# A change to a kernel

A Trainium2 kernel in raw Bass. Each change is traced through the code before it is run; then its result is given, and at the end why.

## The inputs

From the reference program:

~~~python
kernel_name = 'mk_adaln_d1_jaxref_r8_570c22'
~~~

The reference program's inputs, by name, type and shape:

~~~text
L0_attn_x: float32 [8, 512, 128]
L0_attn_Wq: float32 [128, 128]
L0_attn_Wkv: float32 [256, 128]
L0_attn_Wo: float32 [128, 128]
L0_ffn_Wqkv: float32 [6, 128, 3072]
L0_ffn_q_scale: float32 [6, 64]
L0_ffn_k_scale: float32 [6, 64]
L0_ffn_Wo: float32 [6, 1024, 128]
L0_ffn_ln_g: float32 [6, 128]
L0_ffn_ln_b: float32 [6, 128]
L0_ffn_W1: float32 [6, 128, 682]
L0_ffn_b1: float32 [6, 682]
L0_ffn_W2: float32 [6, 341, 128]
L0_ffn_b2: float32 [6, 128]
L0_c: float32 [8, 128]
L0_wmod: float32 [128, 768]
~~~

## The kernel

This version passes the check below. Parts that the changes do not touch are left out, as marked.

~~~python
from contextlib import ExitStack
import numpy as np
import concourse.bass as bass
from concourse import mybir
ALU = mybir.AluOpType
ACT = mybir.ActivationFunctionType
AX = mybir.AxisListType
F32 = mybir.dt.float32
F32R = mybir.dt.float32r
P = 128
BATCH, N, DIM = 8, 512, 128
TILES = N // P
XW = N + 1
DEPTH, HEADS, DH, WIN = 6, 16, 64, 32
INNER = HEADS * DH
IC = INNER // P
WPT = P // WIN
HID = int(DIM * 4 * 2 / 3)
HC = -(-HID // P)
NBANKS, BANK = 8, 512
H_BANKS = ((0, 1), (6, 7), (2, 3))
PASSES = ((0, 0), (0, 1), (1, 0))
LN_EPS = 1e-5
NORM_FLOOR = 1e-24
SS_SCALE = 2.0 ** 24
RN_SHIFT = 12.0 * float(np.log(2.0))
EXP_LN_SET = "natural_log_exp_and_others"
MASKED = -3.0e38
C_IDENT, C_MEAN, C_MASK, C_CAUSAL = 0, P, 2 * P, 2 * P + 4 * WIN
C_ROT = C_CAUSAL + P
C_HEAD = C_ROT + TILES * 2 * 2 * DH
C_LOW = C_HEAD + 4
C_SHIFT = C_LOW + 2
C_THREE = C_SHIFT + 1
C_ONE = C_THREE + 2 * HEADS
C_END = C_ONE + 1
# ... lines 37 to 51 left out
    base = ((half + np.float32(0.4 * DH)) / np.float32(1.4 * DH)).astype(np.float64)
# ... lines 53 to 82 left out
def local_stack(nc, w, LAYERS, const_sb, xT, x_done, w_split, tables):
    NU = LAYERS * BATCH
    ident, ones_mean, mask, rn_shift, three = (
        const_sb[k] for k in ("ident", "ones_mean", "mask", "rn_shift", "three"))
    def alive(u, d):
        return not isinstance(u, int) or 0 <= u + d < NU
    def tiles_done(u, d, t):
        return u * TILES + (TILES * d + t + 1)
    def units_done(u, d, per=1, index=0):
        return u * per + (per * d + index + 1)
    def batch_of(u, d):
        return (u + d) % BATCH if isinstance(u, int) else (u + (d % BATCH)) % BATCH
    def layer_of(u, d):
        return (u + d) // BATCH if isinstance(u, int) else (u + d) // BATCH
    def column(tensor, rows, layer, c=None):
        rows = slice(0, rows) if isinstance(rows, int) else rows
        if isinstance(layer, int):
            return tensor[rows, layer:layer + 1] if c is None else tensor[rows, layer, c:c + 1]
        if c is None:
            return tensor[rows, bass.ds(layer, 1)]
        return tensor[rows, bass.ds(layer, 1), c:c + 1].rearrange("p a c -> p (a c)")
    LOW, HIGH = slice(0, DH), slice(DH, P)
    def columns_of(b, first, width, rows=slice(0, P)):
        if isinstance(b, int):
            return xT[rows, b * XW + first:b * XW + first + width]
        return xT[rows, bass.ds(b * XW + first, width)]
    def halves_done(u, d, half):
        return u * 2 + (2 * d + half + 1)
    def spread_count(u, d, t):
        return u * 256 + (256 * d + 128 * (t // 2 + 1))
    def carry_count(u, d, t):
        per = 64 if t % 2 else 32
        return u * per + (per * d + 32 * ((t + 1) // 2))
    def cols_of(a):
        return slice(a * INNER, (a + 1) * INNER)
    def heads_of(a):
        return slice(a * HEADS, (a + 1) * HEADS)
    with ExitStack() as ctx:
        def sb(name, shape, dtype=F32):
            return ctx.enter_context(nc.sbuf_tensor("st_" + name, shape, dtype))
        def sem(name):
            return ctx.enter_context(nc.semaphore("st_" + name))
# ... lines 125 to 145 left out
        den = sb("den", [P, 2, 2, HEADS])
# ... lines 147 to 154 left out
        ps = ctx.enter_context(nc.psum_tensor("st_ps", [P, NBANKS * BANK], F32))
# ... lines 156 to 160 left out
        KINDS = ("q", "k", "z", "v", "tq", "tk", "pt", "sim", "o", "m1", "m2", "h", "y", "ot")
        PER_UNIT = {k: {"m1": 1, "m2": 1, "h": HC, "y": 1}.get(k, TILES) for k in KINDS}
        ready = {k: sem(k + "_ready") for k in KINDS}
        qk_ready = [ready["q"], ready["k"]]
        taken = {k: sem(k + "_taken") for k in KINDS if k not in ("q", "k")}
        squared, rot_read, rot_done, normed = (
            [sem(f"{k}_{a}") for a in "qk"] for k in ("squared", "rot_read", "rot_done", "normed"))
        ss_sum, ss_ready, rn_ready, rn_final = (sem(k) for k in ("ss_sum", "ss_ready", "rn_ready", "rn_final"))
        xs_high, xs_ready = sem("xs_high"), sem("xs_ready")
        max_ready, shifted, exp_ready, den_ready = sem("max_ready"), sem("shifted"), sem("exp_ready"), sem("den_ready")
        ff_squared, ff_rstd, ff_xn = sem("ff_squared"), sem("ff_rstd"), sem("ff_xn")
        gelu_ready = sem("gelu_ready")
        ff_gain, ff_newton, pool_own = sem("ff_gain"), sem("ff_newton"), sem("pool_own")
        def jobs_of(t):
            def tile(kind, back, *banks):
                d, tt = divmod(t - back, TILES)
                return (kind, d, tt), banks
            feed = {3: [(("m1", -1, 0), (7,))], 0: [(("m2", -2, 0), (7,))], 1: [], 2: [(("y", -2, 0), (7,))]}[t]
            hidden = [(("h", -2, j), H_BANKS[j]) for j in range(HC)] if t == 1 else []
            return [tile("q", 0, 0, 1), tile("tq", 1, 2, 3), tile("k", 0, 4, 5), tile("tk", 1, 6, 7),
                    tile("v", 0, 2, 3), tile("ot", 3, 0, 1), tile("pt", 2, 6, 7), tile("sim", 1, 2, 3), *feed,
                    tile("z", 3, 6), tile("o", 2, 4, 5), *hidden]
        JOBS = [job for t in range(TILES) for job, _ in jobs_of(t)]
        BANKS = [banks for t in range(TILES) for _, banks in jobs_of(t)]
        STARTS = [sum(len(jobs_of(i)) for i in range(t)) for t in range(TILES)]
        FIRST_BANK = {job: banks[0] for job, banks in zip(JOBS, BANKS)}
        def slot_of(kind, d, index):
            first = FIRST_BANK[(kind, d, index)] * BANK
            return ps[:, first:min(first + INNER, NBANKS * BANK)]
# ... lines 190 to 206 left out
        def loop(eng, unit):
            unit(0)
            unit(1)
            with eng.Fori(2, NU - 1) as u:
                unit(u)
            unit(NU - 1)
            unit(NU)
            unit(NU + 1)
        with nc.Block() as block:
            @block.sync
            def _(sp):
                for dst, src in ((ln_g, "ln_g"), (ln_b, "ln_b"), (b1[:, :, :].rearrange("p l c -> p (l c)"), "b1"), (b2, "b2")):
                    sp.dma_start(dst[:, :], w[src]).then_inc(small_in, 16)
                def load_wqkv(layer, kind):
                    a = "qkv".index(kind)
                    src = w_split[layer * 3 + a, :, :] if isinstance(layer, int) \
                        else w_split[bass.ds(layer * 3 + a, 1), :, :].rearrange("l p n -> p (l n)")
                    sp.dma_start(wqkv[:, a, :, :].bitcast(F32).rearrange("p a n -> p (a n)"), src)\
                      .then_inc(wqkv_in[kind], 16)
                def one(name, layer):
                    return w[name][layer, :, :] if isinstance(layer, int) else w[name][bass.ds(layer, 1), :, :]
                def load_wo(layer):
                    src = one("wo", layer)
                    src = src.rearrange("(c p) n -> p c n", p=P) if isinstance(layer, int) else src.rearrange("l (c p) n -> p (l c) n", p=P)
                    sp.dma_start(wo[:, :, :], src).then_inc(wo_in, 16)
                def load_w12(layer):
                    a = one("w1", layer)
                    sp.dma_start(w1[:, :], a if isinstance(layer, int) else a.rearrange("l p n -> p (l n)")).then_inc(w12_in, 16)
                    b = one("w2", layer)
                    b = b if isinstance(layer, int) else b.rearrange("l p n -> (l p) n")
                    full = HID // P
                    sp.dma_start(w2[:, 0:full, :], b[0:full * P, :].rearrange("(c p) n -> p c n", p=P)).then_inc(w12_in, 16)
                    sp.dma_start(w2[0:HID - full * P, full, :], b[full * P:HID, :]).then_inc(w12_in, 16)
                def load_table(layer, t):
                    src = tables[layer, :, t, :] if isinstance(layer, int) \
                        else tables[bass.ds(layer, 1), :, t, :].rearrange("l p n -> p (l n)")
                    sp.dma_start(rot[:, t, :, :].rearrange("p a d -> p (a d)"), src).then_inc(rot_in[t], 16)
                def spread_v(u, t):
                    par = t % 2
                    sp.wait_ge(taken["v"], tiles_done(u, 0, t))
                    sp.wait_ge(ready["o"], tiles_done(u, 0, t))
                    for a in range(2) if t else ():
                        cols = slice(a * INNER // 2, (a + 1) * INNER // 2)
# ... lines 250 to 259 left out
                def unit(u, layer=None, what=None):
                    for t in range(TILES):
                        if what == "wo" and t == 2:
                            sp.wait_ge(ready["z"], tiles_done(u, -1, TILES - 1))
                            sp.wait_ge(small_in, 64)
                            load_wo(layer)
# ... lines 266 to 269 left out
                        if what == "wqkv" and t == TILES - 1:
                            for kind in "qk":
                                sp.wait_ge(ready[kind], tiles_done(u, 0, t))
                                load_wqkv(layer + 1, kind)
                        spread_v(u, t)
                        if what == "wqkv":
                            sp.wait_ge(rot_read[1], tiles_done(u, 0, t))
                            load_table(layer + 1, t)
                    if what == "wqkv":
                        load_wqkv(layer + 1, "v")
                def layer_loads(layer, first, last):
                    u0 = layer * BATCH
                    unit(u0, layer, None if first else "wo")
                    unit(u0 + 1, layer, None if first else "w12")
                    with sp.Fori(2, BATCH - 1) as b:
                        unit(u0 + b)
                    unit(u0 + (BATCH - 1), layer, None if last else "wqkv")
# ... lines 287 to 298 left out
            def _(pe):
                pe.wait_ge(zeroed, 2)
                pe.sem_inc(ready["o"], 2)
                def unit(u):
                    for t in range(TILES):
                        at = STARTS[t]
                        for i, ((kind, d, index), _) in enumerate(jobs_of(t)):
# ... lines 306 to 325 left out
                            elif kind == "z":
                                pe.wait_ge(taken["ot"], tiles_done(u, d, index))
                                pe.wait_ge(wo_in, layer_of(u, d) * 16 + 16)
                                for c in range(IC):
                                    last = pe.matmul(out[:, 0:P], wo[:, c, :], oT[:, c * P:(c + 1) * P],
                                                     start=(c == 0), stop=(c == IC - 1))
                            elif kind in ("tq", "tk"):
                                pe.wait_ge(normed[kind == "tk"], tiles_done(u, d, index))
                                src = qk_rot[:, (kind == "tk") * INNER:(1 + (kind == "tk")) * INNER]
                                for c in range(IC):
                                    last = pe.transpose(out[:, c * P:(c + 1) * P], src[:, c * P:(c + 1) * P], ident)
                            elif kind == "pt":
                                pe.wait_ge(exp_ready, tiles_done(u, d, index))
                                for c in range(IC):
                                    last = pe.transpose(out[:, c * P:(c + 1) * P], s[:, par, c * P:(c + 1) * P], ident)
                            elif kind == "sim":
                                pe.wait_ge(taken["tk"], tiles_done(u, d, index))
                                pe.wait_ge(taken["tq"], tiles_done(u, d, index))
                                for c in range(IC):
                                    for g in range(WPT):
# ... lines 346 to 350 left out
                            elif kind == "o":
                                pe.wait_ge(taken["pt"], tiles_done(u, d, index))
                                pe.wait_ge(vbd_in[par], spread_count(u, d, index))
                                if index:
                                    pe.wait_ge(carry_in[par], carry_count(u, d, index))
                                for c in range(IC):
                                    for g in range(WPT):
                                        last = pe.matmul(
                                            out[g * WIN:(g + 1) * WIN, c * P:(c + 1) * P],
                                            probT[:, c * P + g * WIN:c * P + (g + 1) * WIN],
                                            v_bd[:, par, g, :, c * DH:(c + 1) * DH], start=True, stop=True)
                            elif kind == "ot":
                                pe.wait_ge(taken["o"], tiles_done(u, d, index))
                                for c in range(IC):
                                    last = pe.transpose(out[:, c * P:(c + 1) * P], o[:, c * P:(c + 1) * P], ident)
                            elif kind == "m1":
                                pe.wait_ge(taken["z"], tiles_done(u, d, TILES - 1))
                                last = pe.matmul(out[:, 0:N], ones_mean, columns_of(batch_of(u, d), 0, N),
                                                 start=True, stop=True)
                            elif kind == "m2":
                                pe.wait_ge(ff_squared, units_done(u, d))
                                last = pe.matmul(out[:, 0:N], ones_mean, xc2[:, :], start=True, stop=True)
                            elif kind == "h":
                                rows = min(P, HID - index * P)
                                if index == 0:
# ... lines 376 to 390 left out
            def _(act):
# ... lines 392 to 394 left out
                def round_half(u, d, half):
                    if half == 0:
                        act.wait_ge(x_done, units_done(u, d))
                    if alive(u, d - 1):
                        act.wait_ge(ready["v"], tiles_done(u, d - 1, 2 * half + 1))
                    cols = slice(half * 2 * P, (half + 1) * 2 * P)
                    act.activation(xs[:, 0, cols], columns_of(batch_of(u, d), half * 2 * P, 2 * P), ACT.Copy)\
                       .then_inc(xs_high, 1)
                round_half(0, 0, 0)
                round_half(0, 0, 1)
                def unit(u):
                    for t in range(TILES):
                        n = tiles_done(u, 0, t)
                        start = isinstance(u, int)
                        def square(a):
                            act.wait_ge(qk_ready[a], n)
                            if not (start and n < 2):
                                act.wait_ge(rot_done[a], n - 1)
                            act.activation(qk_sq[:, cols_of(a)], slot_of("qk"[a], 0, t), ACT.Square).then_inc(squared[a], 1)
                        def reciprocal_norm():
                            act.wait_ge(ss_ready, n)
                            if not (start and n < 3):
                                act.wait_ge(normed[1], n - 2)
                            r = rn[:, t % 2, :]
                            act.activation(r, ss[:, t % 2, :], ACT.Ln, scale=SS_SCALE).then_inc(rn_ready, 1)
                            act.wait_ge(rn_ready, 2 * n - 1)
                            act.activation(r, r, ACT.Exp, bias=rn_shift, scale=-0.5).then_inc(rn_ready, 1)
                        d1, t1 = divmod(t - 1, TILES)
                        d2, t2 = divmod(t - 2, TILES)
                        d3, t3 = divmod(t - 3, TILES)
                        if alive(u, 0):
                            square(0)
                        if alive(u, d1):
                            act.wait_ge(ready["tq"], n - 1)
                            if not (start and n < 4):
                                act.wait_ge(ready["sim"], n - 3)
                            act.activation(qT[:, t1 % 2, :], slot_of("tq", d1, t1), ACT.Copy).then_inc(taken["tq"], 1)
                        if alive(u, 0):
                            square(1)
                        if alive(u, d1):
                            act.wait_ge(ready["tk"], n - 1)
                            src = slot_of("tk", d1, t1).rearrange("p (c n) -> p c n", n=P)
                            for a in range(2):
# ... lines 438 to 440 left out
                        if alive(u, d2):
                            act.wait_ge(shifted, n - 2)
                            act.activation(s[:, t2 % 2, :], s[:, t2 % 2, :], ACT.Exp).then_inc(exp_ready, 1)
                        if alive(u, 0):
                            par = t % 2
# ... lines 446 to 448 left out
                            if not (start and n < 3):
                                act.wait_ge(vbd_in[par], spread_count(u, d2, t2))
                            act.activation(v_tok[:, par, :], slot_of("v", 0, t), ACT.Copy).then_inc(taken["v"], 1)
                        if t == 2 and alive(u, 1):
                            round_half(u, 1, 0)
                        if t == 0 and alive(u, 0) and alive(u, -1):
                            round_half(u, 0, 1)
                        if alive(u, d3):
                            act.wait_ge(ready["ot"], n - 3)
                            if not (start and n < 5):
                                act.wait_ge(ready["z"], n - 4)
                            act.activation(oT[:, :], slot_of("ot", d3, t3), ACT.Copy).then_inc(taken["ot"], 1)
                        if alive(u, d2):
                            act.wait_ge(ready["pt"], n - 2)
                            if not (start and n < 4):
                                act.wait_ge(ready["o"], n - 1)
                            act.activation(probT[:, :], slot_of("pt", d2, t2), ACT.Copy).then_inc(taken["pt"], 1)
                        if alive(u, 0):
                            reciprocal_norm()
# ... lines 468 to 491 left out
            def _(dve):
# ... lines 493 to 497 left out
                def remainder_half(u, d, half):
                    dve.wait_ge(xs_high, halves_done(u, d, half))
                    cols = slice(half * 2 * P, (half + 1) * 2 * P)
                    dve.tensor_tensor(xs[:, 1, cols], columns_of(batch_of(u, d), half * 2 * P, 2 * P),
                                      xs[:, 0, cols].bitcast(F32), ALU.subtract).then_inc(xs_ready, 1)
                remainder_half(0, 0, 0)
                remainder_half(0, 0, 1)
                def unit(u):
                    start = isinstance(u, int)
                    for t in range(TILES):
                        n = tiles_done(u, 0, t)
                        d2, t2 = divmod(t - 2, TILES)
                        if t == 1 and alive(u, -2):
                            dve.wait_ge(ff_rstd, units_done(u, -2, 2, 1))
                            dve.scalar_tensor_tensor(xc[:, :], xc[:, :], column(ln_g, P, layer_of(u, -2)), rstd[:, :],
                                                     ALU.mult, ALU.mult).then_inc(ff_gain, 1)
                        def rotate(a):
                            par, cols, heads = t % 2, cols_of(a), heads_of(a)
                            dve.wait_ge(squared[a], n)
                            if a == 0:
                                dve.wait_ge(rot_in[t], layer_of(u, 0) * 16 + 16)
                            if not (start and n < 3):
                                dve.wait_ge(normed[a], n - 2)
                            dve.tensor_reduce(nt[:, 2 + par, heads], qk_sq[:, cols].rearrange("p (h d) -> p h d", d=DH),
                                              AX.X, ALU.add).then_inc(ss_sum, 1)
                            if not (start and n < 2):
                                dve.wait_ge(ready[("tq", "tk")[a]], n - 1)
                            dve.tensor_tensor(
                                qk_rot[:, cols].rearrange("p (h d) -> p h d", d=DH),
                                slot_of("qk"[a], 0, t).rearrange("p (h d) -> p h d", d=DH),
                                rot[:, t, 0, a * DH:(a + 1) * DH].unsqueeze(1).to_broadcast([P, HEADS, DH]), ALU.mult)
                            dve.wait_ge(ss_sum, 2 * n - 1 + a)
                            if a == 1:
                                dve.tensor_scalar(ss[:, par, :], nt[:, 2 + par, :], NORM_FLOOR, None, ALU.max)\
                                   .then_inc(ss_ready, 1)
                            src = slot_of("qk"[a], 0, t).rearrange("p (h g d) -> p h g d", h=HEADS, g=2)
                            dst = qk_sq[:, cols].rearrange("p (h g d) -> p h g d", h=HEADS, g=2)
                            for g in range(2):
                                sines = rot[:, t, 1, a * DH + g * (DH // 2):a * DH + (g + 1) * (DH // 2)]
                                last = dve.tensor_tensor(dst[:, :, g, :], src[:, :, 1 - g, :],
                                                         sines.unsqueeze(1).to_broadcast([P, HEADS, DH // 2]), ALU.mult)
                            last.then_inc(rot_read[a], 1)
# ... lines 540 to 578 left out
                            dve.wait_ge(ff_newton, units_done(u, -2, 4, 3))
                            dve.tensor_scalar(xc[:, :], xc[:, :], 0.5, column(ln_b, P, layer_of(u, -2)), ALU.mult,
                                              ALU.add).then_inc(ff_xn, 1)
                        d3, t3 = divmod(t - 3, TILES)
                        if alive(u, d3):
                            dve.wait_ge(ready["z"], n - 3)
                            for rows, first in ((LOW, 0), (HIGH, 1)):
                                x = columns_of(batch_of(u, d3), t3 * P + first, P, rows)
                                last = dve.tensor_tensor(x, slot_of("z", d3, t3)[rows, 0:P], x, ALU.add)
                            last.then_inc(taken["z"], 1)
                        if alive(u, d2):
                            dve.wait_ge(exp_ready, n - 2)
                            dve.tensor_reduce(den[:, t2 % 2, 0, :], s[:, t2 % 2, :].rearrange("p (h k) -> p h k", h=HEADS),
                                              AX.X, ALU.add).then_inc(den_ready, 1)
                            dve.wait_ge(den_ready, 2 * (n - 2) - 1)
                            dve.reciprocal(den[:, t2 % 2, 1, :], den[:, t2 % 2, 0, :]).then_inc(den_ready, 1)
                        if alive(u, d2):
                            dve.wait_ge(ready["o"], n)
                            dve.wait_ge(den_ready, 2 * (n - 2))
                            if not (start and n < 4):
                                dve.wait_ge(ready["ot"], n - 3)
                            dve.tensor_tensor(
                                o[:, :].rearrange("p (h d) -> p h d", h=HEADS),
                                slot_of("o", d2, t2).rearrange("p (h d) -> p h d", h=HEADS),
                                den[:, t2 % 2, 1, :].unsqueeze(2).to_broadcast([P, HEADS, DH]),
                                ALU.mult).then_inc(taken["o"], 1)
                        if t == 1 and alive(u, -2):
                            for j in range(HC):
                                rows = min(P, HID - j * P)
                                dve.wait_ge(gelu_ready, units_done(u, -2, HC, j))
                                dve.scalar_tensor_tensor(hid[0:rows, j, :], slot_of("h", -2, j)[0:rows, 0:N],
                                                         column(b1, rows, layer_of(u, -2), j), hid[0:rows, j, :],
                                                         ALU.add, ALU.mult).then_inc(taken["h"], 1)
                loop(dve, unit)
            @block.gpsimd
            def _(pool):
                pool.wait_ge(small_in, 64)
                def unit(u):
                    start = isinstance(u, int)
                    for t in range(TILES):
                        n = tiles_done(u, 0, t)
                        par = t % 2
                        def rotate(a):
                            cols = cols_of(a)
                            pool.wait_ge(rot_read[a], n)
                            pool.tensor_tensor(qk_rot[:, cols], qk_rot[:, cols], qk_sq[:, cols], ALU.add).then_inc(rot_done[a], 1)
                        def reciprocal_norms():
                            pool.wait_ge(rn_ready, 2 * n)
                            r, q, w_ = (x[:, par, :] for x in (rn, ss, nt))
                            chain = 3 * n - 3
                            pool.tensor_tensor(w_, r, r, ALU.mult).then_inc(pool_own, 1)
                            pool.wait_ge(pool_own, chain + 1)
                            pool.tensor_tensor(w_, w_, q, ALU.mult).then_inc(pool_own, 1)
                            pool.wait_ge(pool_own, chain + 2)
                            pool.tensor_tensor(w_, three[:, :], w_, ALU.subtract).then_inc(pool_own, 1)
                            pool.wait_ge(pool_own, chain + 3)
                            pool.tensor_tensor(r, r, w_, ALU.mult).then_inc(rn_final, 1)
                        def normalise(a):
                            view = qk_rot[:, cols_of(a)].rearrange("p (h d) -> p h d", d=DH)
                            pool.wait_ge(rn_final, n)
                            pool.wait_ge(rot_done[a], n)
                            pool.tensor_tensor(view, view, rn[:, par, heads_of(a)].unsqueeze(2).to_broadcast([P, HEADS, DH]),
                                               ALU.mult).then_inc(normed[a], 1)
                        if t == 1 and alive(u, -2):
                            chain = units_done(u, -2, 4, 0)
                            pool.wait_ge(ff_rstd, units_done(u, -2, 2, 1))
                            pool.tensor_tensor(xc2[:, :], rstd[:, :], rstd[:, :], ALU.mult).then_inc(ff_newton, 1)
                            pool.wait_ge(ff_newton, chain)
                            pool.tensor_tensor(xc2[:, :], xc2[:, :], var[:, :], ALU.mult).then_inc(ff_newton, 1)
                            pool.wait_ge(ff_newton, chain + 1)
                            pool.tensor_tensor(xc2[:, :], three[:, 0:1].to_broadcast([P, N]), xc2[:, :], ALU.subtract)\
                                .then_inc(ff_newton, 1)
                            pool.wait_ge(ff_newton, chain + 2)
                            pool.wait_ge(ff_gain, units_done(u, -2))
                            pool.tensor_tensor(xc[:, :], xc[:, :], xc2[:, :], ALU.mult).then_inc(ff_newton, 1)
                        if alive(u, 0):
                            rotate(0)
                            rotate(1)
                            reciprocal_norms()
                            normalise(0)
                            normalise(1)
                        d, tt = divmod(t - 1, TILES)
                        if alive(u, d):
                            pool.wait_ge(max_ready, n - 1)
                            scores = s[:, tt % 2, :].rearrange("p (h k) -> p h k", h=HEADS)
                            pool.tensor_tensor(scores, scores, mx[:, tt % 2, :].unsqueeze(2).to_broadcast([P, HEADS, 2 * WIN]),
                                               ALU.subtract).then_inc(shifted, 1)
                loop(pool, unit)
AH = 16
AD = DIM // AH
ATT_EPS = 1e-8
GROUP = 4
GROUPS = AH // GROUP
GP = P // GROUP
SCORE_BANKS = 4
ROW_AT = [i * (i + 1) // 2 * P for i in range(TILES)]
ROWS_END = TILES * (TILES + 1) // 2 * P
KEY_AT = {0: 0, 1: 512, 3: 896, 2: 1024}
PROB_BUFS, PROBT_BUFS = 4, 8
SPLIT_STEPS = (2, 9, 13)
TABLE_STEPS = (0, 4, 6, 11)
def modulated_attention(nc, w, const_sb, mod, xT, x_done, x1_dram, w_split, tables):
# ... lines 681 to 683 left out
    SA, CA, GA, SB, CB, GB = range(6)
    def alive(b, d):
        return not isinstance(b, int) or 0 <= b + d < BATCH
    def head_of(s, back):
        return divmod(s - back, AH)
    def count(b, d, per, index):
        return b * per + (per * d + index + 1)
    with ExitStack() as ctx:
        def sb(name, shape, dtype=F32):
            return ctx.enter_context(nc.sbuf_tensor("at_" + name, shape, dtype))
        def sem(name):
            return ctx.enter_context(nc.semaphore("at_" + name))
        def bank(name, n=1):
            return ctx.enter_context(nc.psum_tensor("at_" + name, [P, n * 512], F32))
# ... lines 698 to 717 left out
        den = sb("den", [P, 2, TILES])
# ... lines 719 to 722 left out
        w_raw = sb("w_raw", [P, INNER])
# ... lines 724 to 741 left out
        M_JOBS = [(0, 0, "round", -1, 2), (1, 0, "q", 0, 1), (2, 0, "k", 0, 1), (3, 0, "x", 1, 0),
# ... lines 743 to 746 left out
        PER = {"q": GROUPS, "k": GROUPS, "round": GROUPS, "v": 1, "wo": 1, "mean0": 1, "var0": 1, "mean1": 1, "var1": 1, "x": 1}
        ready, taken = ({k: sem(f"{k}_{what}") for k in PER} for what in ("ready", "taken"))
        h_ready, x1_ready = sem("h_ready"), taken["wo"]
        def jobs_at(s, part, *kinds):
            return [(kind, d + s // AH, g) for step, p, kind, d, g in M_JOBS
                    if (step, p) == (s % AH, part) and (not kinds or kind in kinds)]
        def loop(eng, batch):
            batch(-1)
            batch(0)
            with eng.Fori(1, BATCH - 1) as b:
                batch(b)
            batch(BATCH - 1)
            batch(BATCH)
        with nc.Block() as block:
# ... lines 761 to 772 left out
                def store_tables(layer):
                    sp.wait_ge(tables_done, layer * TILES + TILES)
                    sp.dma_start(tables[bass.ds(layer, 1), :, :, :].rearrange("l p t n -> p (l t) n"),
                                 rot[:, :, :, :].rearrange("p t a d -> p t (a d)")).then_inc(tables_out, 16)
                def store(b):
                    sp.wait_ge(x1_ready, b + 1)
                    dst = x1_dram[:, b * N:(b + 1) * N] if isinstance(b, int) else x1_dram[:, bass.ds(b * N, N)]
                    sp.dma_start(dst, x1[:, :]).then_inc(x1_out, 16)
                def load(b):
                    sp.wait_ge(ready["x"], b)
                    src = w["x"][b, :, :].rearrange("(t p) d -> p t d", p=P) if isinstance(b, int) \
                        else w["x"][bass.ds(b, 1), :, :].rearrange("b (t p) d -> p (b t) d", p=P)
                    sp.dma_start(x_tok[:, :, :], src).then_inc(x_in, 16)
                def split_weights(layer, a):
                    sp.wait_ge(split_done, layer * 3 + (a + 1))
                    sp.dma_start(w_raw[:, :], w["wqkv"][bass.ds(layer, 1), :, a * INNER:(a + 1) * INNER]
                                 .rearrange("l p n -> p (l n)")).then_inc(raw_in, 16)
                    sp.wait_ge(split_done, layer * 3 + (a + 2))
                    sp.dma_start(w_split[bass.ds(layer * 3 + a, 1), :, :].rearrange("l p n -> p (l n)"),
                                 w_parts[:, :, :].bitcast(F32).rearrange("p a n -> p (a n)")).then_inc(parts_out, 16)
# ... lines 793 to 814 left out
                def score(b, h, i):
                    k = h * TILES + i
                    if i == 0:
                        pe.wait_ge(qm_ready, count(b, 0, AH, h))
                        if h % GROUP == 0:
                            pe.wait_ge(taken["k"], count(b, 0, GROUPS, h // GROUP))
                    if not (isinstance(b, int) and b == 0 and h == 0):
                        pe.wait_ge(exp_ready, count(b, 0, AH * TILES, k - SCORE_BANKS))
                    pe.matmul(ps_score[i][:, 0:(i + 1) * P], qm[:, h % 2, i * P:(i + 1) * P],
                              k4[:, h // GROUP % 2, 0:(i + 1) * P], start=True, stop=True).then_inc(scores_ready, 1)
                def transpose(b, d, h, part):
                    if part == 0:
                        pe.wait_ge(weights_ready, count(b, d, AH, h))
                    if not (isinstance(b, int) and b + d == 0 and h == 0):
                        pe.wait_ge(t_copied[part], count(b, d, AH, h - 1))
                    for j in ((0,), (1, 3, 2))[part]:
                        for i in range(j, TILES):
                            at = KEY_AT[j] + (i - j) * P
                            last = pe.transpose(ps_t[:, at:at + P],
                                                probs[:, h % PROB_BUFS, ROW_AT[i] + j * P:ROW_AT[i] + (j + 1) * P], ident)
                    last.then_inc(t_ready[part], 1)
# ... lines 836 to 881 left out
                def m_products(b, s, part):
                    for job in jobs_at(s, part):
                        if alive(b, job[1]):
                            m_product(b, job)
                def batch(b):
                    for s in range(AH):
                        dt, ht = head_of(s, 3)
                        for i in range(TILES):
                            if alive(b, 0):
                                score(b, s, i)
                            if i in (1, 2) and alive(b, dt):
                                transpose(b, dt, ht, i - 1)
                            if i == 1:
                                m_products(b, s, 0)
                        m_products(b, s, 1)
                loop(pe, batch)
            @block.scalar
            def _(act):
# ... lines 900 to 934 left out
                def exponentials(b, h, i):
                    act.wait_ge(max_ready, count(b, 0, AH * TILES, h * TILES + i))
                    if i == 0 and not (isinstance(b, int) and b == 0 and h < PROB_BUFS):
                        act.wait_ge(t_ready[1], count(b, 0, AH, h - PROB_BUFS))
                    act.activation(probs[:, h % PROB_BUFS, ROW_AT[i]:ROW_AT[i] + (i + 1) * P],
                                   ps_score[i][:, 0:(i + 1) * P], ACT.Exp, bias=nmx[:, h % 2, i:i + 1],
                                   accum_out=den[:, h % 2, i:i + 1]).then_inc(exp_ready, 1)
                def copy_transposed(b, d, h, part):
                    act.wait_ge(t_ready[part], count(b, d, AH, h))
                    if part == 0 and not (isinstance(b, int) and b + d == 0 and h < PROBT_BUFS):
                        act.wait_ge(ready["round"], count(b, d, GROUPS, (h - PROBT_BUFS) // GROUP))
                    cols = (slice(0, KEY_AT[1]), slice(KEY_AT[1], ROWS_END))[part]
                    act.activation(probT[:, h % PROBT_BUFS, cols], ps_t[:, cols], ACT.Copy).then_inc(t_copied[part], 1)
                def batch(b):
                    for s in range(AH):
# ... lines 950 to 962 left out
            def _(dve):
# ... lines 964 to 968 left out
                dve.wait_ge(zeroed, 3)
                dve.tensor_tensor(silu[:, 1, :], cT[:, :], silu[:, 0, :], ALU.mult).then_inc(silu_ready, 1)
                dve.wait_ge(mod_ready, 1)
                dve.tensor_copy(mod[:, :, :].rearrange("p j b -> p (j b)"), ps_m[:, 0:6 * BATCH]).then_inc(mod_taken, 1)
# ... lines 973 to 977 left out
                for j in (GA, GB):
                    g = mod[:, j, :]
                    dve.wait_ge(mod_done, step)
                    dve.tensor_scalar(sign[:, :], g, 0.0, 2.0, ALU.is_ge, ALU.mult).then_inc(mod_done, 1)
                    dve.wait_ge(mod_done, step + 1)
                    dve.tensor_scalar(sign[:, :], sign[:, :], -1.0, None, ALU.add).then_inc(mod_done, 1)
                    dve.wait_ge(mod_done, step + 2)
                    dve.tensor_tensor(g, g, sign[:, :], ALU.mult).then_inc(mod_done, 1)
                    dve.wait_ge(mod_done, step + 3)
                    dve.scalar_tensor_tensor(g, g, 0.25, sign[:, :], ALU.max, ALU.mult).then_inc(mod_done, 1)
                    step += 4
                dve.wait_ge(mod_done, step)
                def modulation(b, d, j, rows=slice(0, P)):
                    return mod[rows, j, b + d:b + d + 1] if isinstance(b, int) else mod[rows, j, bass.ds(b + d, 1)]
                def columns_of(b, d, rows=slice(0, P), first=0):
                    if isinstance(b, int):
                        return xT[rows, (b + d) * XW + first:(b + d) * XW + first + N]
                    return xT[rows, bass.ds((b + d) * XW + first, N)]
                def finish_norm(b, d, second):
                    centred, root_, square, variance = (x[:, second, :] for x in (xc, rstd, sq, var))
                    chain = count(b, d, 5, -1)
                    dve.wait_ge(root[second], count(b, d, 2, 1))
                    dve.tensor_tensor(square, root_, root_, ALU.mult).then_inc(newton[second], 1)
                    dve.wait_ge(newton[second], chain + 1)
                    dve.tensor_tensor(square, square, variance, ALU.mult).then_inc(newton[second], 1)
                    dve.scalar_tensor_tensor(centred, centred, modulation(b, d, CB if second else CA), root_,
                                             ALU.mult, ALU.mult)
                    dve.wait_ge(newton[second], chain + 2)
                    dve.tensor_scalar(square, square, -0.5, 1.5, ALU.mult, ALU.add).then_inc(newton[second], 1)
                    dve.wait_ge(newton[second], chain + 3)
                    dve.tensor_tensor(centred, centred, square, ALU.mult).then_inc(newton[second], 1)
                    dve.wait_ge(newton[second], chain + 4)
                    if not second and alive(b, 0):
# ... lines 1011 to 1021 left out
                def take(b, job):
                    kind, d, g = job
                    if kind == "q":
                        dve.wait_ge(high_ready, count(b, d, 2 * GROUPS, 2 * g))
                        dve.scalar_tensor_tensor(q4[:, g % 2, :], high[:, :].bitcast(F32), low_q, q_full[:, :],
                                                 ALU.mult, ALU.add).then_inc(taken["q"], 1)
                    elif kind == "k":
                        dve.wait_ge(high_ready, count(b, d, 2 * GROUPS, 2 * g + 1))
                        if not (isinstance(b, int) and b + d == 0 and g < 2):
                            dve.wait_ge(scores_ready, count(b, d, AH * TILES, (g - 1) * GROUP * TILES - 1))
                        dve.scalar_tensor_tensor(k4[:, g % 2, :], high[:, :].bitcast(F32), low_k, ps_m[:, :],
                                                 ALU.mult, ALU.add).then_inc(taken["k"], 1)
                    elif kind == "wo":
                        dve.wait_ge(ready["wo"], count(b, d, 1, 0))
                        dve.wait_ge(x1_out, count(b, d, 1, 0) * 16)
                        dve.scalar_tensor_tensor(x1[:, :], ps_m[:, :], modulation(b, d, GA), columns_of(b, d),
                                                 ALU.mult, ALU.add).then_inc(taken["wo"], 1)
                    elif kind == "round":
                        dve.wait_ge(ready["round"], count(b, d, GROUPS, g))
# ... lines 1041 to 1058 left out
                def pick_head(b, d, h):
                    if h % GROUP == 0:
                        dve.wait_ge(taken["q"], count(b, d, GROUPS, h // GROUP))
                    if not (isinstance(b, int) and b + d == 0 and h < 2):
                        dve.wait_ge(scores_ready, count(b, d, AH * TILES, TILES * (h - 1) - 1))
                    dve.tensor_scalar(qm[:, h % 2, :], q4[:, h // GROUP % 2, :].bitcast(F32),
                                      head[:, h % GROUP:h % GROUP + 1], None, ALU.mult).then_inc(qm_ready, 1)
                def mask(b, d, h, i):
                    dve.wait_ge(scores_ready, count(b, d, AH * TILES, h * TILES + i))
                    diagonal = ps_score[i][:, i * P:(i + 1) * P]
                    dve.tensor_tensor(diagonal, diagonal, causal, ALU.add).then_inc(masked, 1)
                def maximum(b, h, i):
                    dve.wait_ge(masked, count(b, 0, AH * TILES, h * TILES + i))
                    dve.tensor_reduce(nmx[:, h % 2, i:i + 1], ps_score[i][:, 0:(i + 1) * P],
                                      AX.X, ALU.max, negate=True).then_inc(max_ready, 1)
                def reciprocals(b, d, h):
                    dve.wait_ge(exp_ready, count(b, d, AH * TILES, TILES * (h + 1) - 1))
                    if not (isinstance(b, int) and b + d == 0 and h < 2):
                        dve.wait_ge(weights_ready, count(b, d, AH, h - 2))
                    dve.tensor_scalar(rden[:, h % 2, 0, :], den[:, h % 2, :], ATT_EPS, None, ALU.add).then_inc(rden_own, 1)
                    dve.wait_ge(rden_own, count(b, d, 2 * AH, 2 * h))
                    dve.reciprocal(rden[:, h % 2, 1, :], rden[:, h % 2, 0, :]).then_inc(rden_own, 1)
# ... lines 1081 to 1105 left out
            def _(pool):
# ... lines 1107 to 1109 left out
                def rotary_tables(layer, t):
                    if t == 0:
                        pool.wait_ge(tables_out, layer * 16 + 16)
                    for part in range(2):
                        last = pool.tensor_tensor(rot[:, t, part, :], rot_base[t][part],
                                                  qk_scale[:, part, bass.ds(layer, 1), :].rearrange("p l d -> p (l d)"), ALU.mult)
                    last.then_inc(tables_done, 1)
                def split(layer, a):
                    pool.wait_ge(raw_in, layer * 48 + (16 * a + 16))
                    pool.wait_ge(parts_out, layer * 48 + (16 * a + 16))
                    pool.tensor_tensor(w_parts[:, 0, :], w_raw[:, :], one.to_broadcast([P, INNER]), ALU.mult).then_inc(high_done, 1)
                    pool.wait_ge(high_done, layer * 3 + (a + 1))
                    pool.tensor_tensor(w_parts[:, 1, :], w_raw[:, :], w_parts[:, 0, :].bitcast(F32), ALU.subtract)\
                        .then_inc(split_done, 1)
# ... lines 1124 to 1126 left out
                            split(b - 1, SPLIT_STEPS.index(s))
                        if s in TABLE_STEPS and not isinstance(b, int):
                            rotary_tables(b - 1, TABLE_STEPS.index(s))
                        d, h = head_of(s, 1)
                        if not alive(b, d):
                            continue
                        pool.wait_ge(rden_own, count(b, d, 2 * AH, 2 * h + 1))
                        for i in range(TILES):
                            row = probs[:, h % PROB_BUFS, ROW_AT[i]:ROW_AT[i] + (i + 1) * P]
                            last = pool.tensor_tensor(row, row, rden[:, h % 2, 1, i:i + 1].to_broadcast([P, (i + 1) * P]),
                                                      ALU.mult)
                        last.then_inc(weights_ready, 1)
                loop(pool, batch)
def last_residual(nc, const_sb, mod, xT, x1_dram, out):
    ident = const_sb["ident"]
    GB = 5
    with ExitStack() as ctx:
        x1 = ctx.enter_context(nc.sbuf_tensor("lr_x1", [P, BATCH, N], F32))
        y = ctx.enter_context(nc.sbuf_tensor("lr_y", [P, BATCH, N], F32))
        y_tok = ctx.enter_context(nc.sbuf_tensor("lr_y_tok", [P, BATCH, N], F32))
        ps = [ctx.enter_context(nc.psum_tensor(f"lr_ps{i}", [P, N], F32)) for i in range(BATCH)]
        x1_in, y_ready, t_ready, t_taken, stored = (
            ctx.enter_context(nc.semaphore("lr_" + k)) for k in ("x1_in", "y_ready", "t_ready", "t_taken", "stored"))
        with nc.Block() as block:
            @block.sync
            def _(sp):
                sp.dma_start(x1[:, :, :].rearrange("p b n -> p (b n)"), x1_dram[:, :]).then_inc(x1_in, 16)
                for b in range(BATCH):
                    sp.wait_ge(t_taken, b + 1)
                    sp.dma_start(out[b, :, :].rearrange("(t p) d -> p t d", p=P),
                                 y_tok[:, b, :].rearrange("p (t d) -> p t d", d=DIM)).then_inc(stored, 16)
                sp.wait_ge(stored, 16 * BATCH)
            @block.vector
            def _(dve):
                dve.wait_ge(x1_in, 16)
                for b in range(BATCH):
                    for rows, first in ((slice(0, DH), b * XW), (slice(DH, P), b * XW + 1)):
                        last = dve.scalar_tensor_tensor(y[rows, b, :], xT[rows, first:first + N], mod[rows, GB, b:b + 1],
                                                        x1[rows, b, :], ALU.mult, ALU.add)
                    last.then_inc(y_ready, 1)
            @block.tensor
            def _(pe):
                for b in range(BATCH):
                    pe.wait_ge(y_ready, b + 1)
                    for t in range(TILES):
                        last = pe.transpose(ps[b][:, t * P:(t + 1) * P], y[:, b, t * P:(t + 1) * P], ident)
                    last.then_inc(t_ready, 1)
            @block.scalar
            def _(act):
                for b in range(BATCH):
                    act.wait_ge(t_ready, b + 1)
                    act.activation(y_tok[:, b, :], ps[b][:, :], ACT.Copy).then_inc(t_taken, 1)
def adaln_block(nc, w, out):
    with ExitStack() as ctx:
        consts = ctx.enter_context(nc.sbuf_tensor("consts_sb", [P, C_END], F32))
        xT = ctx.enter_context(nc.sbuf_tensor("xT_sb", [P, BATCH * XW], F32))
        mod = ctx.enter_context(nc.sbuf_tensor("mod_sb", [P, 6, BATCH], F32))
        w_split = nc.dram_tensor("wqkv_parts", [DEPTH * 3, P, 2 * INNER], F32, kind="Internal").ap()
        tables = nc.dram_tensor("rotary_tables", [DEPTH, P, TILES, 4 * DH], F32, kind="Internal").ap()
        x1_dram = nc.dram_tensor("x1_dims_first", [P, BATCH * N], F32, kind="Internal").ap()
        consts_in = ctx.enter_context(nc.semaphore("consts_in"))
        x_done = ctx.enter_context(nc.semaphore("x_done"))
        with nc.Block() as block:
            @block.sync
            def _(sp):
                sp.dma_start(consts[:, :], w["consts"]).then_inc(consts_in, 16)
                sp.wait_ge(consts_in, 16)
# ... lines 1194 to 1221 left out
def kernel(**inputs):
# ... lines 1223 to 1226 left out
    for name, value in _layouts(inputs).items():
        value = np.ascontiguousarray(value)
        arrays["in_" + name] = value
        w[name] = nc.dram_tensor("in_" + name, value.shape, mybir.dt.from_np(value.dtype), kind="ExternalInput").ap()
    out = nc.dram_tensor("out_dram", (BATCH, N, DIM), F32, kind="ExternalOutput").ap()
# ... lines 1232 to 1235 left out
~~~

## The check

Each version is built for the chip and then run in the instruction-level simulator with its race detector on. The run must end, and the outputs must be finite and agree with the reference within bounds. A version can fail by a data race, a semaphore race, a deadlock, NaN or inf, wrong values, a read of memory that it has not written, or a refusal by the build. The simulator fills memory that was never written with NaN and refuses most reads of bytes that still belong to an earlier tile.

## Change 1, to the kernel above

~~~diff
--- before.py
+++ after.py
@@ -1136,6 +1136,8 @@
                             last = pool.tensor_tensor(row, row, rden[:, h % 2, 1, i:i + 1].to_broadcast([P, (i + 1) * P]),
                                                       ALU.mult)
                         last.then_inc(weights_ready, 1)
+                        if s == 0:
+                            pool.affine_select(w_raw[:, 0:384].rearrange("p (a n) -> p a n", n=P), w_raw[:, 0:384].rearrange("p (a n) -> p a n", n=P), [[0, 3], [1, P]], ALU.is_ge, 0.0, 0, -1)
                 loop(pool, batch)
 def last_residual(nc, const_sb, mod, xT, x1_dram, out):
     ident = const_sb["ident"]
~~~

### Trace

1. The diff has one hunk, in `modulated_attention`, gpsimd `batch`. After `last.then_inc(weights_ready, 1)` it adds, for `s == 0`, a `pool.affine_select` in place on `w_raw[:, 0:384]` viewed as [128, 3, 128], pattern `[[0, 3], [1, P]]`, `ALU.is_ge`, fill 0.0, base 0, channel multiplier -1. It touches only SBUF `w_raw`. It adds no wait and no increment.

2. Legality. `w_raw = sb("w_raw", [P, INNER])` is F32 with INNER = 16*64 = 1024 columns, so 0:384 is in bounds and 3*128 = 384 splits evenly. Input and output are the same SBUF bytes, with no PSUM, and the Trainium skill only bars GpSimd from PSUM. No new allocation is made. Nothing printed suggests a refusal.

3. Which trips reach the line. At s = 0, `head_of(0, 1)` is divmod(-1, 16) = (-1, 15), so d = -1 and h = 15. For b = -1 and b = 0, `alive(b, -1)` is false and `continue` skips it. Inside `eng.Fori(1, BATCH - 1)` b is not an int, so `alive` is true for b = 1..6. For b = 7 and b = 8 it is true as well (batches 6 and 7). The instruction therefore runs eight times.

4. Who else uses `w_raw`. The sync queue writes it: `sp.dma_start(w_raw[:, :], ...).then_inc(raw_in, 16)` after `sp.wait_ge(split_done, layer * 3 + (a + 1))`. Pool reads it in `split`, after `pool.wait_ge(raw_in, layer * 48 + (16 * a + 16))`. Splits run at `SPLIT_STEPS = (2, 9, 13)` with layer b - 1.

5. Question: is the load for (layer b - 1, a = 0) ordered against the new access at step 0 of batch b? Middle trip b = 3, layer 2: the load waits for split_done >= 7. `split` itself requires split_done to start one above its own count, because the store side waits `layer * 3 + (a + 2)` after split a. So 7 is reached by split (1, 2) at s = 13 of batch 2. Pool increments it there, before s = 0 of batch 3. From then on the load of layer 2 may be in flight.

6. What Pool has waited for by the new line: raw_in for split (1, 2), which is 48 + 48 = 96; at s = 0 `rotary_tables(2, 0)` waits `tables_out` >= 48; then `rden_own` for head 15 of batch 2. The load of (2, 0) brings raw_in to 112, and Pool waits for 112 only at s = 2. So the landing of that load is not ordered before the new access by any printed wait.

7. Opposite direction: could the load be held until the affine_select finishes? The new instruction increments nothing. The preceding `weights_ready` and `tables_done` increments complete independently of it, and the load's own gate, split_done >= 7, is a step older. The sync loop calling `split_weights` is partly left out, so an extra wait there cannot be read. A later Pool increment would also have to come between s = 0 and the s = 2 wait for raw_in, which leaves little room; the printed gates supply none. The DMA write and the Pool read-write therefore overlap the same columns 0:384 unordered.

8. First trip b = 1: the same gap holds with layer 0, split_done >= 1 and raw_in 16 awaited only at s = 2. If that load has not landed, columns 0:384 may never have been written; whether setup clears `w_raw` lies in left-out lines. This is a possible uninitialised read, depending on timing.

9. Effect on values: if the load lands first, the select keeps column n where n - p >= 0 and zeroes the rest in each of three 128-column blocks. `split` then writes damaged high and remainder parts to `w_parts`, which the sync queue stores to `w_split`, corrupting the q weights of the later stack. If the load lands afterwards, the values survive.

10. Last trips: b = 7 and b = 8 run no `split` since b is an int there, and split (5, 2) at b = 6, s = 13 precedes them on Pool after its raw_in wait. No load of `w_raw` is then in flight, so these two trips look harmless.

11. Weighing: the missing order between the weight load into `w_raw` and the step-0 access recurs for b = 1..6 on the printed waits and comes first. An uninitialised read at b = 1 and wrong q weights are timing-dependent companions. The forecast is a data race on `w_raw` between the sync DMA and the gpsimd select.

Verdict before the run: it fails with a data race (chance of passing: 4 in 100).

### Result

The version failed with a data race.

~~~text
RaceCondition: Single-core race (core 0)
READ(at_w_raw) without proper synchronization with prior op WRITE(at_w_raw) that updates at_raw_in to 16, but this READ only waited on at_raw_in >= 0. The prior op is SDMA packets on HWDGE queue of SP (qSPDynamicHW) engines 0,1,2,3,4,5,6,7,8,9,10,11,12,13,14,15 (#10 on engine 0).
Prior Instruction I-103 :  SP DMACopy out=[dt.float32@at_w_raw_set:[[1024, 128], [1, 1024]], R64[SP_bcreg0_lo:SP_bcreg0_hi]] in=[dt.float32@in_wqkv_set:R[SP_tmp_101][[3072, 128], [1, 1024]], R64[SP_bcreg0_lo:SP_bcreg0_hi]] queue=qSPDynamicHW mode=Copy oob_is_err=True cce_op=AluOpType.bypass single_packet=False ant_dge_precooked=True  update:S[at_raw_in]+=16
Current Instruction I-4582 :  PL TensorScalarAffineSelect out=[dt.float32@at_w_raw_set:[[1024, 128], [1, 384]]] in=[R[Pool_zero], dt.float32@at_w_raw_set:[[1024, 128], [1, 384]]] base=0 pattern=[[0, 3], [1, 128]] channel_multiplier=-1 compare_op=AluOpType.is_ge fill_value=nan 
~~~

## Trying a fix

Steps 5 to 8 found it: I-103 is the b = 1 load raising at_raw_in to 16; Pool's I-4582 waited only >= 0. Waiting for 16 would damage weights, so the load must follow the select, which on that trip needs columns 0:384 written beforehand.

~~~diff
--- before.py
+++ after.py
@@ -748,4 +748,5 @@
         ready, taken = ({k: sem(f"{k}_{what}") for k in PER} for what in ("ready", "taken"))
         h_ready, x1_ready = sem("h_ready"), taken["wo"]
+        raw_clear = sem("raw_clear")
         def jobs_at(s, part, *kinds):
             return [(kind, d + s // AH, g) for step, p, kind, d, g in M_JOBS
@@ -786,4 +787,6 @@
                 def split_weights(layer, a):
                     sp.wait_ge(split_done, layer * 3 + (a + 1))
+                    if a == 0:
+                        sp.wait_ge(weights_ready, layer * AH + AH)
                     sp.dma_start(w_raw[:, :], w["wqkv"][bass.ds(layer, 1), :, a * INNER:(a + 1) * INNER]
                                  .rearrange("l p n -> p (l n)")).then_inc(raw_in, 16)
@@ -1132,4 +1135,6 @@
                             continue
                         pool.wait_ge(rden_own, count(b, d, 2 * AH, 2 * h + 1))
+                        if s == 0:
+                            pool.affine_select(w_raw[:, 0:384].rearrange("p (a n) -> p a n", n=P), w_raw[:, 0:384].rearrange("p (a n) -> p a n", n=P), [[0, 3], [1, P]], ALU.is_ge, 0.0, 0, -1)
                         for i in range(TILES):
                             row = probs[:, h % PROB_BUFS, ROW_AT[i]:ROW_AT[i] + (i + 1) * P]
@@ -1137,6 +1142,6 @@
                                                       ALU.mult)
                         last.then_inc(weights_ready, 1)
-                        if s == 0:
-                            pool.affine_select(w_raw[:, 0:384].rearrange("p (a n) -> p a n", n=P), w_raw[:, 0:384].rearrange("p (a n) -> p a n", n=P), [[0, 3], [1, P]], ALU.is_ge, 0.0, 0, -1)
+                pool.memset(w_raw[:, 0:384], 0.0).then_inc(raw_clear, 1)
+                pool.wait_ge(raw_clear, 1)
                 loop(pool, batch)
 def last_residual(nc, const_sb, mod, xT, x1_dram, out):
~~~

The select now precedes the increment bringing `weights_ready` to 16 * b, which the layer b - 1 load awaits. No cycle arises: `split_weights` already waited there for the split at s = 2, after the select. The full load restores the values. Risks are one more semaphore, a left-out access to `w_raw` that meets the memset, and a layer argument unlike b - 1. These seem small. Chance of passing: 85 in 100.

The patched version passed the check.

The pass confirms that the select may run at `s == 0` once the load follows it; the patched version was not run on a chip. The patch cures the fault; the load can no longer start at the end of the previous trip, as its printed gate allowed. That the first select "needs columns 0:384 written beforehand" is a guess at left-out lines, and no run tested the patch without the `memset`.

## Why change 1 failed

The deciding rule comes from the message and from the Trainium skill's DMA page: only the full completion count says that the data has landed. Before the change, the wait on `raw_in` in `split` protected Pool's reads of `w_raw`. A chip would be harmed too (not run): unordered, Pool may read stale bytes, and if the load has landed the select zeroes columns with n < p of real weights before `split` takes them.

The trace in hindsight. The forecast was right. Steps 5 to 8 decided it, and they hold on the printed waits. Steps 5 and 6 recount for layer 2: 7, 96, 48 and 112. One phrase of step 7 is wrong: the gate `split_done` >= 7 is not "a step older", since by step 5 it is reached at s = 13 of batch 2, three steps before s = 0 of batch 3. This does not touch the argument. The failing run settles step 2's legality question, since the version built and ran to the select, and it shows that on the first trip no left-out wait ordered the two, the doubt in step 7. Step 7's sync loop, step 8's initial state of `w_raw` and step 10's "run no `split`" rested on left-out lines, since the guard of `split` is not printed. The runs leave that initial state open, because the patched version clears the columns itself. The wrong q weights of step 9 were never seen in a run; in the patched version each load follows the select and overwrites what it left, and the outputs agree with the reference.

To carry over. When an added instruction touches a DMA-filled buffer, check that a wait for that load's full completion count is ordered before the instruction at that point in the loop, on its own engine or through a chain of waits, and not merely a few steps later, or that the load is ordered after the instruction.
